# Selective-scan block with resampled feed-forward stage over sixteen feature maps

A Trainium2 kernel in raw Bass, and a series of changes to it. Each change is traced through the code, then its result is given.

Each of 16 samples is cut into 8 chunks of 512 tokens, and a chunk G takes 24 slots; every engine walks the same slots through `run`, calling its unit, its `c_part`, its `a_part` and then the plan rows that are due. The scalar engine makes the decays, the vector engine scans, Pool multiplies by `cs`, and the tensor engine reduces the products into `py` in two halves of four groups. Each half is then added to the `dskip`-scaled `xcs`, gated by `zs`, projected by `out` together with `x1o`, copied to `os_` and stored. Rows of the plan share three PSUM banks `cb` in ring order, and each engine meets a row after its own `LAG`, except that the scalar engine takes `X` and `Z` at its `batch` slot. Counting semaphores order the engines, with thresholds computed from G, from the sample or from a row's place in the plan.

## The inputs

The reference program's inputs, by name, type and shape:

~~~text
x: float32 [16, 64, 64, 96]
L0_conv_W1: float32 [384, 96]
L0_conv_b1: float32 [384]
L0_conv_W2: float32 [96, 384]
L0_conv_b2: float32 [96]
L0_conv_coef: float32 [384, 3]
L1_conv_W_in: float32 [384, 96]
L1_conv_conv_w: float32 [192, 3]
L1_conv_conv_b: float32 [192]
L1_conv_W_x: float32 [38, 192]
L1_conv_W_dt: float32 [192, 6]
L1_conv_b_dt: float32 [192]
L1_conv_A_log: float32 [192, 16]
L1_conv_D: float32 [192]
L1_conv_W_out: float32 [96, 192]
~~~

## The kernel

This version passes the check below. Parts that the changes do not touch are left out, as marked.

~~~python
from contextlib import ExitStack
import numpy as np
import concourse.bass as bass
from concourse import mybir
F32 = mybir.dt.float32
BF16 = mybir.dt.bfloat16
ALU = mybir.AluOpType
ACT = mybir.ActivationFunctionType
NS, HH, WW, C = 16, 64, 64, 96
L = HH * WW
GROUP = 3
HID = 384
NF = HID // 128
GW, GH = 100, 98
NB = GW // 4
BC = 4 * GH
DI, DSTATE, RANK = 192, 16, 6
T = 512
NC8 = L // T
NJ, NQ = DI // 32, DSTATE // 4
NU = NJ * NQ
NG = NU // 3
NHC, NAV, NHS = 6, 8, 6
XB_H = 8
LEAD = 2
RING = 3
BATCH = 8
AT = {
    "pe": dict(pb=1, red=5),
    "act": dict(xn=8, y=(21, 9), d=16, mid=23, batch=BATCH + 6),
    "dve": dict(),
    "pool": dict(u=23, bc=(16, 21), y=(17, 5)),
    "sp": dict(rd=(1, 2, 3, 5), ru=(6, 8, 10, 12), cs=(15, 16, 17, 18), dl=20, du=4, x1=21, out=19),
}
LAG = {"pe": 0, "act": 6, "dve": 3, "pool": 2, "sp": 1}
UNRINGED = ("SLD", "WLD", "DLD")
BATCHED = ("X", "Z", "DBC", "DT")
def s_steps():
    out = []
    for b in range(HH // XB_H):
        out += [("ST", b), ("SA", b), ("SB", b)]
    return out
def w_steps():
    out = []
    for b in range(NB + 3):
        if b < NB:
            out.append(("W_up", b))
        if 1 <= b <= NB:
            out += [("W_f", b - 1, f) for f in range(NF)]
        if b >= 3 and (b % 2 == 0 or b == NB + 2):
            out.append(("W_dn", (b - 3) // 2))
        if 2 <= b <= NB + 1:
            out.append(("W_2", b - 2))
    return out
def d_steps():
    return [(h, k) for k in range(NC8) for h in ("D_lo", "D_hi")]
W_HEAD = 62
OFFSET = {"S": 2, "D": 1}
def even(steps, lo, hi):
    free = [p for p in range(lo, hi + 1) if not BATCH <= p % NU < BATCH + 2]
    return [(free[i * len(free) // len(steps)], st) for i, st in enumerate(steps)]
def mamba_rows(k, z_only=False):
    at = k * NU + BATCH
    x = [] if z_only else [("X", k, 0), ("X", k, 1)]
    rows = [(at, st) for st in x + [("Z", k, 0)]] + [(at + 1, ("Z", k, 1))]
    return rows + ([] if z_only else [(at + 5, ("DBC", k)), (at + 9, ("DT", k, 0)), (at + 9, ("DT", k, 1))])
def stage_rows(s, w_head, w_tail, d):
    rows, w = [], w_steps()
    if s:
        rows += [(0, ("SLD", 0))] + even(s_steps(), 3, 84) + [(90, ("SG1", 0)), (95, ("SG2", 0))]
    if w_head:
        rows += [(91, ("WLD", 0)), (100, ("WG", 0))] + even(w[:2], 100, 103) + even(w[2:W_HEAD], 105, NC8 * NU - 1)
    if w_tail:
        rows += even(w[W_HEAD:], 0, 86)
    if d:
        rows += [(88, ("DLD", 0)), (94, ("DG", 0))] + even(d_steps(), 96, 133) + [(138, ("DG1", 0)), (143, ("DG2", 0))]
    return rows
def padded(rows):
    rows = sorted(rows, key=lambda r: r[0])
    n = sum(st[0] not in UNRINGED for _, st in rows)
    return rows + [(rows[-1][0], ("PAD", i)) for i in range(-n % RING)]
def plan_of(kind):
    rows = stage_rows(kind in ("first", "full"), kind in ("first", "full"), kind in ("first", "full", "tail"),
                      kind in ("first", "full", "tail"))
    for k in range(NC8):
        if kind != "last" or k < NC8 - LEAD:
            rows += mamba_rows(k)
        elif k == NC8 - LEAD:
            rows += mamba_rows(k, True)
        rows.append((k * NU + 11, ("PAD", -1) if kind == "first" and k == 0 else ("OUT", k)))
    if kind == "last":
        rows.append((NC8 * NU + 11, ("OUT", NC8)))
    return padded(rows)
def plan_before():
    rows = [r for r in stage_rows(False, True, False, False) if r[0] > 140]
    for k in (NC8 - 2, NC8 - 1):
        rows += [r for r in mamba_rows(k) if not (k == NC8 - 2 and r[1][0] == "Z")]
    return padded(rows)
def head_before():
    return [st for p, st in stage_rows(True, True, False, False) if 90 <= p <= 140]
def alone(*streams):
    rows = []
    for steps in streams:
        rows += [(i / len(steps), st) for i, st in enumerate(steps)]
    return padded(rows)
def build(nc, A):
    ctx = ExitStack()
    with ctx:
        def sb(name, shape, dt=F32):
            return ctx.enter_context(nc.sbuf_tensor(name, shape, dt))
        def ps(name, shape):
            return ctx.enter_context(nc.psum_tensor(name, shape, F32))
        def sem(name):
            return ctx.enter_context(nc.semaphore(name))
        t1_d = nc.dram_tensor("t1_scratch", [NS, GW, HH * C], F32, kind="Internal").ap()
        v2_d = nc.dram_tensor("v2_scratch", [NS, HH, GW, C], F32, kind="Internal").ap()
        xt_d = nc.dram_tensor("xt_scratch", [NS, C, L], F32, kind="Internal").ap()
        x1_d = nc.dram_tensor("x1_scratch", [NS, C, L], F32, kind="Internal").ap()
        dl_d = nc.dram_tensor("delta_scratch", [2, DI, T], F32, kind="Internal").ap()
        du_d = nc.dram_tensor("deltax_scratch", [2, DI, T], F32, kind="Internal").ap()
        dc_d = nc.dram_tensor("c_scratch", [2, DSTATE, T], F32, kind="Internal").ap()
# ... lines 122 to 186 left out
        w2t = hc[:, 0, 0:NF * C].rearrange("p (f c) -> p f c", f=NF)
        cwb = hs[0:C, 0:2, :].rearrange("p a b -> p (a b)")[:, 0:2 * C * 3]
        winx = hs[0:C, 2, 0:DI]
        sels = hs[0:C, 5, :]
        coef = hs[:, 3, 0:3 * NF].rearrange("p (f k) -> p f k", f=NF)
        fcst = hs[:, 4, 0:NF]
        state = sb("state", [128, NG, 3])
        zero_state = sb("zero_state", [128, 1])
        os_ = sb("os_", [128, 4, C])
        yv = sb("yv", [C, T])
        cb = ps("cb", [128, RING, 512])
        b3 = ps("b3", [128, 3, 512])
        pb = ps("pb", [128, 512])
        py = ps("py", [128, 512])
        ld_w = sem("ld_w")
        sp_passed = sem("sp_passed")
        zset = sem("zset")
        setup_v = sem("setup_v")
        setup_a = sem("setup_a")
# ... lines 206 to 234 left out
        ru_ld = [sem("ru_ld0"), sem("ru_ld1")]
        cs_ld = [sem("cs_ld0"), sem("cs_ld1")]
        pe_b = sem("pe_b")
        act_a = sem("act_a")
        dve_bu = sem("dve_bu")
        dve_h = sem("dve_h")
        pool_st = sem("pool_st")
        pool_hc = sem("pool_hc")
        pe_red = sem("pe_red")
        act_y = sem("act_y")
        act_d = sem("act_d")
        pool_y = sem("pool_y")
        pool_g = sem("pool_g")
        out_st = sem("out_st")
        xtok = A["x"].rearrange("s h w c -> s (h w) c")
        otok = A["out"].rearrange("s h w c -> s (h w) c")
        def tok(ap, s, t0_, n):
            v = ap[bass.ds(s, 1), t0_:t0_ + n, :].rearrange("o t c -> (o t) c")
            return v.rearrange("(i p) c -> p i c", p=128)
        loads = [
            (up_w[:, :, :], A["up_w"]), (up_h[:, :], A["up_h"]), (dn_h[:, :], A["dn_h"]),
            (dn_w[:, :], A["dn_w"]), (ident[:, :], A["ident"]), (gavg[:, :], A["gavg"]),
# ... lines 257 to 274 left out
        N_FREE = len(loads) - 2
        HEAD = w_steps()[:W_HEAD] + [("WLD", 0), ("WG", 0)]
        SETUP_STEPS = 3
        N_SETUP = 12
        BEFORE = [alone([("SLD", 0)] + s_steps() + [("SG1", 0), ("SG2", 0)]),
                  alone([("WLD", 0), ("WG", 0)] + w_steps(), [("SLD", 0)] + s_steps()),
                  alone([("DLD", 0), ("DG", 0)] + d_steps() + [("DG1", 0), ("DG2", 0)], head_before()), plan_before()]
        FIRST, FULL, TAIL, LAST = [plan_of(kind) for kind in ("first", "full", "tail", "last")]
        LOOPS = NS - 2
        def ringed(plan):
            return sum(st[0] not in UNRINGED for _, st in plan)
        UF = ringed(FULL)
# ... lines 287 to 292 left out
        class Steps:
            def __init__(self, plan, base, thirds, s, prev=None, whole_w=False):
                self.plan, self.base, self.thirds, self.s, self.prev = plan, base, thirds, s, prev
                self.whole_w = whole_w
                self.at = {st: i for i, st in enumerate(st for _, st in plan if st[0] not in UNRINGED)}
            def find(self, st, user):
                if st in self.at and (st not in HEAD or user in HEAD or self.whole_w):
                    return self.at[st]
                before = {p: i for i, p in enumerate(p for _, p in self.prev if p[0] not in UNRINGED)}
                return before[st] - len(before)
            def sample(self, st):
                if st[0][0] == "W":
                    return self.s + (2 if st in HEAD and not self.whole_w else 1)
                return self.s + OFFSET[st[0][0]]
            def done(self, i):
                return count(pe_conv, self.base + i + 1)
            def freed(self, i):
                return count(cb_free[i % RING], self.thirds + (i // RING + 1))
            def freed_all(self, steps):
                last = [max([i for i in steps if i % RING == p], default=None) for p in range(RING)]
                return [(cb_free[p], self.freed(i)) for p, i in enumerate(last) if i is not None]
        def run(when, unit_fn, step_fn, a_fn, c_fn):
            def iteration(st, chunks, units, last=False):
                todo = list(st.plan)
                for k in chunks:
                    for n in range(NU):
                        if units and k < NC8:
                            unit_fn(st.s, k, n)
                        c_fn(st, k, n)
                        if not (last and k + LEAD >= NC8):
                            a_fn(st, k, n)
                        while todo and when(todo[0]) <= k * NU + n:
                            step_fn(st, todo.pop(0)[1])
                for _, step in todo:
                    step_fn(st, step)
            for plan, base, s, whole_w in zip(BEFORE[:3], starts, (-2, -1, -1), (False, True, False)):
                st = Steps(plan, base, base // RING, s, None, whole_w)
                for _, step in plan:
                    step_fn(st, step)
            iteration(Steps(BEFORE[3], starts[3], starts[3] // RING, -1, BEFORE[2]), (NC8 - 2, NC8 - 1), False)
            iteration(Steps(FIRST, base_full, base_full // RING, 0, BEFORE[3]), range(NC8), True)
            for s in range(1, LOOPS):
                base = base_full + s * UF
                iteration(Steps(FULL, base, base // RING, s, FULL), range(NC8), True)
            iteration(Steps(TAIL, base_tail, base_tail // RING, NS - 2, FULL), range(NC8), True)
            base = base_tail + ringed(TAIL)
            iteration(Steps(LAST, base, base // RING, NS - 1, TAIL), range(NC8 + 1), True, last=True)
        def count(sm, v):
            return max(v, 0)
        def ahead(s, k):
            return (s, k + LEAD) if k + LEAD < NC8 else (s + 1, k + LEAD - NC8)
        block = ctx.enter_context(nc.Block())
        @block.sync
        def _(sp):
# ... lines 347 to 352 left out
            def load_xb(x, b):
                sp.dma_start(xb[:, b % 2], tok(xtok, x, b * T, T)).then_inc(xb_ld[b % 2], 16)
            def load_t1(w, m):
                src = t1_d[bass.ds(w, 1)].rearrange("o w f -> (o w f)").rearrange(
                    "(i p c) -> p i c", p=128, c=C)[:, 5 * m:5 * m + 5, :]
                sp.dma_start(t1r[:, m % 2], src).then_inc(t1_ld[m % 2], 16)
            def load_rr(d, m):
                src = v2_d[bass.ds(d, 1), 4 * m:4 * m + 4].rearrange("o h w c -> (o h) w c").rearrange(
                    "h w c -> w h c")
                sp.dma_start(rr[:, m % 2], src).then_inc(rr_ld[m % 2], 16)
            def load_xt(d, k):
                src = xt_d[bass.ds(d, 1), :, k * T:(k + 1) * T].rearrange("o c t -> (o c) t")
                sp.dma_start(xt[:, k % 2], src).then_inc(xt_ld[k % 2], 16)
            def step(st, key):
                name, b = key[:2]
                if name in BATCHED or name in ("OUT", "PAD"):
# ... lines 369 to 432 left out
            def load_x1c(s, k):
                for p in range(2):
                    sp.wait_ge(x1_st[p], count(x1_st[p], (s + 1) * 64))
                    sp.sem_inc(sp_passed, 1)
                sp.wait_ge(act_xn, count(act_xn, (s * NC8 + k) * 2))
                sp.sem_inc(sp_passed, 1)
                src = x1_d[bass.ds(s, 1), :, k * T:(k + 1) * T].rearrange("o c t -> (o c) t")
                sp.dma_start(x1c[:, :], src).then_inc(x1c_ld, 16)
            def load_x1o(s, k):
                src = x1_d[bass.ds(s, 1), :, k * T:(k + 1) * T].rearrange("o c t -> (o c) t")
                sp.dma_start(x1o[:, :], src).then_inc(x1o_ld, 16)
            def a_part(st, k, n):
                s2, k2 = ahead(st.s, k)
                G2 = s2 * NC8 + k2
# ... lines 447 to 460 left out
            def c_part(st, k, n):
                G = st.s * NC8 + k
                at = AT["sp"]
                if not ((G < -1 or G + 1 >= NS * NC8)):
                    p = (k + 1) % 2
                    if n == at["du"]:
                        sp.wait_ge(pool_u, count(pool_u, G + 2))
                        sp.sem_inc(sp_passed, 1)
                        sp.dma_start(du_d[p].rearrange("(t p) f -> p t f", p=C), dlt[:, :, :]).then_inc(du_st, 16)
                    if n == at["rd"][0]:
                        sp.wait_ge(dl_st, count(dl_st, (G + 2) * 16))
                        sp.sem_inc(sp_passed, 1)
                        sp.wait_ge(act_a, count(act_a, G * NU))
                        sp.sem_inc(sp_passed, 1)
                    if n == at["ru"][0]:
                        sp.wait_ge(du_st, count(du_st, (G + 2) * 16))
                        sp.sem_inc(sp_passed, 1)
                        sp.wait_ge(dve_bu, count(dve_bu, G * NG))
                        sp.sem_inc(sp_passed, 1)
                    if n == at["cs"][0]:
                        sp.wait_ge(dc_st, count(dc_st, (G + 2) * 16))
                        sp.sem_inc(sp_passed, 1)
                        sp.wait_ge(pool_hc, count(pool_hc, G * NU))
                        sp.sem_inc(sp_passed, 1)
                    for r in range(4):
                        rows = slice(32 * r, 32 * r + 32)
                        if n == at["rd"][r]:
                            sp.dma_start(rep_d[rows, p], dl_d[p].rearrange("(j p) f -> p j f", p=32))\
                                .then_inc(rd_ld[p], 16)
                        if n == at["ru"][r]:
                            sp.dma_start(rep_u[rows, p], du_d[p].rearrange("(j p) f -> p j f", p=32))\
                                .then_inc(ru_ld[p], 16)
                        if n == at["cs"][r]:
                            src = dc_d[p].rearrange("(q r) f -> r q f", r=4)[r].partition_broadcast(32)
                            sp.dma_start(cs[rows, p], src).then_inc(cs_ld[p], 16)
                if n == at["out"] and not (G < 1):
                    i = st.at[("OUT", k)]
                    sp.wait_ge(cb_free[i % RING], st.freed(i))
                    sp.sem_inc(sp_passed, 1)
                    k1, s1 = (k - 1) % NC8, st.s + (k - 1) // NC8
                    sp.dma_start(tok(otok, s1, k1 * T, T), os_[:, :, :]).then_inc(out_st, 16)
                if n == at["out"] and k < NC8 and not (G < 0):
                    load_x1o(st.s, k)
            run(lambda row: row[0] + LAG["sp"], lambda s, k, n: None, step, a_part, c_part)
            sp.wait_ge(out_st, count(out_st, NS * NC8 * 16))
            sp.sem_inc(sp_passed, 1)
            sp.wait_ge(xt_st, count(xt_st, NS * 128))
            sp.sem_inc(sp_passed, 1)
            for p in range(2):
                for ld in (rd_ld, ru_ld, cs_ld):
                    sp.wait_ge(ld[p], count(ld[p], NS * NC8 // 2 * 64))
                    sp.sem_inc(sp_passed, 1)
        @block.tensor
        def _(pe):
            pe.wait_ge(ld_w, count(ld_w, 16 * len(loads)))
            pe.wait_ge(setup_v, count(setup_v, 5))
            for f in range(NF):
# ... lines 518 to 524 left out
            pe.wait_ge(setup_a, count(setup_a, 2))
            def step(st, key):
                if key[0] in UNRINGED:
                    return
# ... lines 529 to 555 left out
                elif name in ("SG1", "DG1"):
                    v = int(name == "DG1")
                    pe.wait_ge(dve_d if v else dve_s, count(dve_d if v else dve_s, x * (5 if v else 4) + 1 + v))
                    mm = pe.matmul(bank[0:C, 0:1], gavg[:, :], mv[:, v, 0:1], start=True, stop=True)
                elif name in ("SG2", "DG2"):
                    v = int(name == "DG2")
                    pe.wait_ge(dve_d if v else dve_s, count(dve_d if v else dve_s, x * (5 if v else 4) + 3 + v))
                    mm = pe.matmul(bank[0:C, 0:1], gavg[:, :], vv[:, v:v + 1], start=True, stop=True)
                elif name == "WG":
# ... lines 565 to 608 left out
            def batched(st, key, bank):
# ... lines 610 to 612 left out
                if name == "X":
                    t = key[2]
                    pe.wait_ge(act_xn, count(act_xn, G2 * 2 + 2))
                    for tap in range(3):
                        mm = pe.matmul(bank[0:C, :], wtap[:, tap, t, :], xn[:, k2 % 2, tap:tap + T],
                                       start=(tap == 0), stop=(tap == 2))
                    return mm
                if name == "Z":
                    t = key[2]
                    return pe.matmul(bank[0:C, :], winz[:, C * t:C * t + C], xn[:, (k + 1) % 2, 2:T + 2],
                                     start=True, stop=True)
                if name == "DBC":
                    for t in range(2):
                        mm = pe.matmul(bank[:, :], wx[:, t, :], xcs[:, k2 % 4, t, :], start=(t == 0), stop=(t == 1))
                    return mm
                t = key[2]
                rows = slice(32 + 64 * t, 32 + 64 * t + RANK)
                return pe.matmul(bank[0:C, :], wdt[rows, C * t:C * t + C], dbc[rows, :], start=True, stop=True)
            def out(st, k, bank):
                G = st.s * NC8 + k
                p = (k - 1) % 4
                pe.wait_ge(pool_g, count(pool_g, G * 2))
                pe.wait_ge(x1o_ld, count(x1o_ld, G * 16))
                for b in range(4):
                    tb = slice(128 * b, 128 * b + 128)
                    o = bank[:, C * b:C * b + C]
                    for t in range(2):
                        pe.matmul(o, xcs[:, p, t, tb], wo[:, t, :], start=(t == 0), stop=False)
                    mm = pe.matmul(o, x1o[:, tb], ident[0:C, 0:C], start=False, stop=True)
                return mm
            def spread_b(G, k, g):
                if g == 0:
                    pe.wait_ge(pool_bc, count(pool_bc, G * 2 + 2))
                pe.wait_ge(dve_bu, count(dve_bu, G * NG + g))
                pe.matmul(pb[:, :], selb[:, g % NQ, :], bc3[:, k % 4, :], start=True, stop=True).then_inc(pe_b, 1)
            def reduce(s, k, g):
                G = s * NC8 + k
                hf, q = g // NQ, g % NQ
                pe.wait_ge(pool_hc, count(pool_hc, G * NU + 3 * g + 3))
                if q == 0:
                    pe.wait_ge(act_y, count(act_y, G * 2 + hf))
                for j in range(3):
                    mm = pe.matmul(py[32 * j:32 * j + 32, :], rsel[:, :], hc[:, (3 * g + j) % NHC, :],
                                   start=(q == 0), stop=(q == NQ - 1), skip_group_check=True)
                mm.then_inc(pe_red, 1)
            def unit(s, k, n):
                G = s * NC8 + k
                if G == 0 and n == 0:
                    spread_b(G, k, 0)
                if n % 3 == AT["pe"]["pb"]:
                    if n // 3 + 1 < NG:
                        spread_b(G, k, n // 3 + 1)
                    elif not (G + 1 == NS * NC8):
                        spread_b(G + 1, k + 1, 0)
                if n % 3 == AT["pe"]["red"] % 3 and n >= AT["pe"]["red"]:
                    reduce(s, k, (n - AT["pe"]["red"]) // 3)
            def c_part(st, k, n):
                G = st.s * NC8 + k
                late = n + NU - AT["pe"]["red"]
                if late < NU and late % 3 == 0 and not (G < 1):
                    reduce(st.s + (k - 1) // NC8, (k - 1) % NC8, late // 3)
            run(lambda row: row[0], unit, step, lambda st, k, n: None, c_part)
        @block.scalar
        def _(act):
            act.wait_ge(ld_w, count(ld_w, 16 * len(loads)))
            act.activation(nega[:, :, :], nega[:, :, :], ACT.Exp).then_inc(setup_a, 1)
            act.activation(selb[:, :, :].rearrange("p q m -> p (q m)"), sels, ACT.Copy).then_inc(setup_a, 1)
            act.wait_ge(setup_v, count(setup_v, N_SETUP))
            def step(st, key):
# ... lines 682 to 690 left out
                if name == "OUT":
                    G = st.s * NC8 + b
                    act.wait_ge(out_st, count(out_st, (G - 1) * 16))
                    act.wait_ge(pe_conv, st.done(i))
                    act.activation(os_[:, :, :].rearrange("p b c -> p (b c)"), bank[:, 0:4 * C], ACT.Copy).then_inc(fr, 1)
                    return
                x = st.sample(key)
# ... lines 698 to 716 left out
                if out is not None:
                    act.wait_ge(pe_conv, st.done(i))
                    act.activation(out, src, ACT.Copy).then_inc(fr, 1)
                elif name == "W_f":
                    f = key[2]
# ... lines 722 to 737 left out
            def batched(st, key, i):
                name, k = key[:2]
                s2, k2 = ahead(st.s, k)
                G2 = s2 * NC8 + k2
                bank = cb[0:C, i % RING, :]
                full = cb[:, i % RING, :]
                fr = cb_free[i % RING]
                if name == "X":
                    t = key[2]
                    act.wait_ge(pe_conv, st.done(i))
                    act.activation(xcs[:, k2 % 4, t, :], bank, ACT.Silu, bias=tapb[:, t:t + 1]).then_inc(fr, 1)
                elif name == "Z":
                    t = key[2]
                    act.wait_ge(pool_g, count(pool_g, (G2 - LEAD) * 2))
                    act.wait_ge(pe_conv, st.done(i))
                    act.activation(zs[:, (k + 1) % 2, t, :], bank, ACT.Silu).then_inc(fr, 1)
                elif name == "DBC":
                    act.wait_ge(dc_st, count(dc_st, G2 * 16))
                    act.wait_ge(pe_conv, st.done(i))
                    act.wait_ge(pool_bc, count(pool_bc, G2 * 2))
                    act.activation(bc3[0:DSTATE, k2 % 4, :], full[0:DSTATE, :], ACT.Copy).then_inc(act_hi, 1)
                    act.activation(dbc[:, :], full, ACT.Copy).then_inc(fr, 1)
                else:
                    t = key[2]
                    act.wait_ge(du_st, count(du_st, G2 * 16))
                    act.wait_ge(pe_conv, st.done(i))
                    act.activation(dlt[:, t, :], bank, ACT.Softplus, bias=bdt[:, t:t + 1]).then_inc(fr, 1)
            def unit(s, k, n):
                G = s * NC8 + k
                j = 3 * (n // 12) + n % 3
                q = n // 3 % NQ
                if n == 0:
                    act.wait_ge(rd_ld[k % 2], count(rd_ld[k % 2], s * (4 * 64) + (k // 2 + 1) * 64))
                act.wait_ge(dve_h, count(dve_h, G * NU + n + 1 - NAV))
                act.activation(av[:, n % NAV, :], rep_d[:, k % 2, j, :], ACT.Exp, scale=nega[:, q, j:j + 1])\
                    .then_inc(act_a, 1)
            def a_part(st, k, n):
                if n == AT["act"]["mid"]:
                    s2, k2 = ahead(st.s, k)
                    act.wait_ge(pool_bc, count(pool_bc, (s2 * NC8 + k2) * 2 + 1))
                    act.activation(bc3[64:64 + DSTATE, k2 % 4, :], dbc[64:64 + DSTATE, :], ACT.Copy).then_inc(act_mid, 1)
                if n != AT["act"]["xn"]:
                    return
                s2, k2 = ahead(st.s, k)
                G2 = s2 * NC8 + k2
                if k2 == 0:
                    act.wait_ge(dve_d, count(dve_d, s2 * 5 + 5))
                    act.wait_ge(pool_d, count(pool_d, s2 + 1))
                    act.activation(gna[:, :], gn1[:, :], ACT.Copy).then_inc(act_gn, 1)
                    act.wait_ge(act_gn, count(act_gn, s2 + 1))
                act.wait_ge(act_xn, count(act_xn, G2 * 2))
                act.activation(xn[:, k2 % 2, 0:2], zero2[:, :] if k2 == 0 else xn[:, (k2 - 1) % 2, T:T + 2], ACT.Copy)\
                    .then_inc(act_xn, 1)
                act.wait_ge(x1c_ld, count(x1c_ld, (G2 + 1) * 16))
                act.activation(xn[:, k2 % 2, 2:T + 2], x1c[:, :], ACT.Identity,
                               bias=gna[:, 1:2], scale=gna[:, 0:1]).then_inc(act_xn, 1)
            def when(row):
                if row[1][0] in ("X", "Z"):
                    return row[1][1] * NU + AT["act"]["batch"]
                return row[0] + LAG["act"]
            def c_part(st, k, n):
                if n == AT["act"]["d"] and 0 <= st.s * NC8 + k + 1 < NS * NC8:
                    for hf in range(2):
                        xc = xcs[:, (k + 1) % 4, hf, :]
                        act.wait_ge(pool_u, count(pool_u, st.s * NC8 + k + 2))
                        act.activation(xc, xc, ACT.Copy, scale=dskip[:, hf:hf + 1]).then_inc(act_d, 1)
                G = st.s * NC8 + k - (AT["act"]["y"].index(n) if n in AT["act"]["y"] else 0)
                if n in AT["act"]["y"] and not (G < 0) and not (n == AT["act"]["y"][0] and k == NC8):
                    hf = AT["act"]["y"].index(n)
                    act.wait_ge(pool_y, count(pool_y, G * 2 + hf))
                    act.wait_ge(pe_red, count(pe_red, G * NG + (hf + 1) * NQ))
                    act.activation(yv[:, :], py[0:C, :], ACT.Copy).then_inc(act_y, 1)
            run(when, unit, step, a_part, c_part)
        @block.vector
        def _(dve):
            dve.memset(wx[:, :, :], 0.0).then_inc(zset, 1)
            dve.memset(bc3[:, :, :], 0.0).then_inc(zset, 1)
            dve.memset(mhalf[:, :], -0.5)
            dve.memset(zero_state[:, :], 0.0)
            dve.memset(zero2[:, :], 0.0).then_inc(zset, 1)
            dve.wait_ge(ld_w, count(ld_w, 16 * len(loads)))
            n_set = [0]
            def setup(ins):
                n_set[0] += 1
                ins.then_inc(setup_v, 1)
                dve.wait_ge(setup_v, count(setup_v, n_set[0]))
# ... lines 824 to 835 left out
            dve.tensor_copy(wlin[:, :], cb[0:C, 0, 0:C]).then_inc(cb_free[0], 1)
            dve.tensor_tensor(cbase[:, :], cb[0:C, 1, 0:1], b2t[:, :], ALU.add).then_inc(cb_free[1], 1)
            dve.tensor_copy(spare[:, 2:3], cb[0:C, 2, 0:1]).then_inc(cb_free[2], 1)
            assert n_set[0] == N_SETUP
            def step(st, key):
                name, b = key[:2]
                if name in ("SLD", "WLD") or name in BATCHED or name == "OUT":
                    return
                if name == "DLD":
                    x = st.sample(key)
                    dve.wait_ge(dve_w, count(dve_w, x * 2 + 2))
                    dve.scalar_tensor_tensor(out=wtot[:, :], in0=wlin[:, :], scalar=gnd[:, 0:1], in1=ident[0:C, 0:C],
                                             op0=ALU.mult, op1=ALU.add).then_inc(dve_d, 1)
                    return
                i = st.at[key]
# ... lines 851 to 864 left out
                elif name in ("SG1", "DG1"):
# ... lines 866 to 872 left out
                    dve.scalar_tensor_tensor(out=vv[:, v:v + 1], in0=dm[:, v:v + 1], scalar=dm[:, v:v + 1],
                                             in1=mv[:, v, 1:2], op0=ALU.mult, op1=ALU.add).then_inc(sm, 1)
                elif name in ("SG2", "DG2"):
                    v = int(name == "DG2")
                    sm, pl, gn = (dve_d, pool_d, gn1) if v else (dve_s, pool_s, gnx)
                    dve.wait_ge(pe_conv, st.done(i))
                    dve.tensor_scalar(ve[:, v:v + 1], bank[0:C, 0:1], 1e-5, None, ALU.add).then_inc(fr, 1)
                    dve.wait_ge(pl, count(pl, x + 1))
                    dve.scalar_tensor_tensor(out=gn[:, 1:2], in0=mg[:, v:v + 1], scalar=-1.0, in1=gn[:, 0:1],
                                             op0=ALU.mult, op1=ALU.mult).then_inc(sm, 1)
                elif name == "WG":
                    dve.wait_ge(dve_s, count(dve_s, x * 4 + 4))
                    dve.wait_ge(pe_conv, st.done(i))
                    dve.tensor_scalar(w1a[:, :], w1t[:, :], gnx[:, 0:1], None, ALU.mult).then_inc(dve_w, 1)
                    dve.tensor_copy(gnd[:, :], gnx[:, :]).then_inc(dve_w, 1)
                    dve.tensor_tensor(b1a[:, :], bank[:, 0:NF], b1t[:, :], ALU.add).then_inc(fr, 1)
                elif name == "DG":
                    dve.wait_ge(pe_conv, st.done(i))
                    dve.tensor_tensor(cst[:, :], bank[0:C, 0:1], cbase[:, :], ALU.add).then_inc(fr, 1)
                elif name == "D_hi":
                    for bank_free, n_free in st.freed_all([i, st.find(("D_lo", b), key)]):
# ... lines 894 to 899 left out
            def unit(s, k, n):
                G = s * NC8 + k
# ... lines 902 to 904 left out
                if n % 3 == 0:
                    dve.wait_ge(pe_b, count(pe_b, G * NG + g + 1))
                    dve.wait_ge(dve_h, count(dve_h, G * NU + n))
                    dve.tensor_tensor(b3[:, :, :], rep_u[:, k % 2, 3 * hf:3 * hf + 3, :],
                                      pb[:, None, :].broadcast_to([128, 3, T]), ALU.mult).then_inc(dve_bu, 1)
                    dve.wait_ge(pool_st, count(pool_st, G * NG + g + 1 - NHS // 3))
                    dve.wait_ge(dve_bu, count(dve_bu, G * NG + g + 1))
                dve.wait_ge(act_a, count(act_a, G * NU + n + 1))
                start = state[:, g, n % 3:n % 3 + 1] if k > 0 else zero_state[:, 0:1]
                dve.tensor_tensor_scan(hs[:, n % NHS, :], av[:, n % NAV, :], b3[:, n % 3, :], start, ALU.mult, ALU.add)\
                    .then_inc(dve_h, 1)
            run(lambda row: row[0] + LAG["dve"], unit, step, lambda st, k, n: None, lambda st, k, n: None)
        @block.gpsimd
        def _(pool):
            pool.wait_ge(zset, count(zset, 3))
            def step(st, key):
                if key[0] in ("SG2", "DG2"):
                    v = int(key[0] == "DG2")
                    x = st.sample(key)
                    i = st.at[key]
                    pool.wait_ge(cb_free[i % RING], st.freed(i))
                    if v:
                        pool.wait_ge(act_gn, count(act_gn, x))
                    gn = gn1 if v else gnx
                    pool.tensor_tensor(gn[:, 0:1], ve[:, v:v + 1], mhalf[:, :], ALU.pow)\
                        .then_inc(pool_d if v else pool_s, 1)
            def unit(s, k, n):
                G = s * NC8 + k
                g = n // 3
                if n == 0:
                    pool.wait_ge(cs_ld[k % 2], count(cs_ld[k % 2], s * (4 * 64) + (k // 2 + 1) * 64))
                if n % 3 == 0:
                    pool.wait_ge(pe_red, count(pe_red, G * NG + g + 1 - NHC // 3))
                pool.wait_ge(dve_h, count(dve_h, G * NU + n + 1))
                pool.tensor_tensor(hc[:, n % NHC, :], hs[:, n % NHS, :], cs[:, k % 2, g % NQ, :], ALU.mult)\
                    .then_inc(pool_hc, 1)
                if n % 3 == 2:
                    pool.tensor_copy(state[:, g, :], hs[:, n % NHS - 2:n % NHS + 1, T - 1]).then_inc(pool_st, 1)
            def a_part(st, k, n):
                if n in AT["pool"]["bc"]:
                    s2, k2 = ahead(st.s, k)
                    G2 = s2 * NC8 + k2
                    if st.s >= 0:
                        pool.wait_ge(pool_hc, count(pool_hc, (G2 - LEAD) * NU + n + 1))
                    else:
                        pool.wait_ge(pool_s, count(pool_s, 2))
                        pool.wait_ge(pool_u, count(pool_u, G2))
                    if n == AT["pool"]["bc"][0]:
                        i = st.at[("DBC", k)]
                        pool.wait_ge(cb_free[i % RING], st.freed(i))
                        pool.tensor_tensor(dbc[64:64 + DSTATE, :], dbc[0:DSTATE, :], bc3[0:DSTATE, k2 % 4, :], ALU.subtract)\
                            .then_inc(pool_bc, 1)
                    else:
                        pool.wait_ge(act_mid, count(act_mid, G2 + 1))
                        pool.tensor_tensor(bc3[32:32 + DSTATE, k2 % 4, :], dbc[64:64 + DSTATE, :],
                                           bc3[64:64 + DSTATE, k2 % 4, :], ALU.subtract).then_inc(pool_bc, 1)
                    pool.wait_ge(pool_bc, count(pool_bc, G2 * 2 + 1 + AT["pool"]["bc"].index(n)))
                if n == AT["pool"]["u"]:
                    s2, k2 = ahead(st.s, k)
                    G2 = s2 * NC8 + k2
                    pool.wait_ge(dl_st, count(dl_st, (G2 + 1) * 16))
                    pool.tensor_tensor(dlt[:, :, :], dlt[:, :, :], xcs[:, k2 % 4], ALU.mult).then_inc(pool_u, 1)
            def c_part(st, k, n):
                if n not in AT["pool"]["y"]:
                    return
                hf = AT["pool"]["y"].index(n)
                G = st.s * NC8 + k - hf
                if G < 0 or (hf == 0 and k == NC8):
                    return
                xc = xcs[:, G % 4, hf, :]
                pool.wait_ge(act_d, count(act_d, G * 2 + 2))
                pool.wait_ge(act_y, count(act_y, G * 2 + hf + 1))
                pool.tensor_tensor(xc, xc, yv[:, :], ALU.add).then_inc(pool_y, 1)
                pool.wait_ge(pool_y, count(pool_y, G * 2 + hf + 1))
                pool.tensor_tensor(xc, xc, zs[:, G % 2, hf, :], ALU.mult).then_inc(pool_g, 1)
            run(lambda row: row[0] + LAG["pool"], unit, step, a_part, c_part)
def resampling():
    k = np.arange(-31, 32)
    def up(n):
        j, w = np.arange(n)[:, None], np.arange(64)[None, :]
        a = np.exp(2j * np.pi * k * (j / n - w / 64)[..., None]).sum(-1).real
        return (a + 2 * np.cos(2 * np.pi * 32 * j / n) * (-1.0) ** w) / 64
    def down(n):
        i, j = np.arange(64)[:, None], np.arange(n)[None, :]
        a = np.exp(2j * np.pi * k * (i / 64 - j / n)[..., None]).sum(-1).real
        return (a + np.cos(2 * np.pi * 32 * j / n) * (-1.0) ** i) / n
    up_w = np.zeros((128, 2, GW), np.float32)
    up_h = np.zeros((128, 2 * GH), np.float32)
    for r in range(2):
        up_w[64 * r:64 * r + 64, r] = up(GW).T
        up_h[64 * r:64 * r + 64, GH * r:GH * r + GH] = up(GH).T
    dn_w = np.zeros((GW, 96), np.float32)
    dn_w[:, 0:64] = down(GW).T
    return up_w, up_h, down(GH).T.astype(np.float32), dn_w
def selectors():
    sel = np.zeros((96, 2 * NQ, 128), np.float32)
    for q in range(2 * NQ):
        for m in range(128):
            for part in range(3):
                sel[32 * part + 4 * q + m // 32, q, m] = 1
    rsel = np.tile(np.eye(32, dtype=np.float32), (4, 1))
    return sel.reshape(96, -1), rsel
def kernel(**inputs):
# ... lines 1008 to 1028 left out
    aps = {k[3:]: nc.dram_tensor(k, a.shape, mybir.dt.from_np(a.dtype), kind="ExternalInput").ap()
           for k, a in arrays.items()}
    aps["out"] = nc.dram_tensor("out", (NS, HH, WW, C), F32, kind="ExternalOutput").ap()
# ... lines 1032 to 1035 left out
~~~

## The check

Each version is built for the chip and then run in the instruction-level simulator with its race detector on. The run must end, and the outputs must be finite and agree with the reference within bounds. A version can fail by a data race (a PSUM bank conflict among them), a semaphore race, a deadlock, NaN or inf, wrong values, a read of memory that it has not written, or a refusal by the build. The simulator fills memory that was never written with NaN and refuses most reads of bytes that still belong to an earlier tile.

## Change 1, to the kernel above

~~~diff
--- before.py
+++ after.py
@@ -87,9 +87,9 @@
             rows += mamba_rows(k)
         elif k == NC8 - LEAD:
             rows += mamba_rows(k, True)
-        rows.append((k * NU + 11, ("PAD", -1) if kind == "first" and k == 0 else ("OUT", k)))
+        rows.append((k * NU + 7, ("PAD", -1) if kind == "first" and k == 0 else ("OUT", k)))
     if kind == "last":
-        rows.append((NC8 * NU + 11, ("OUT", NC8)))
+        rows.append((NC8 * NU + 7, ("OUT", NC8)))
     return padded(rows)
 def plan_before():
     rows = [r for r in stage_rows(False, True, False, False) if r[0] > 140]
~~~

The change moves each output projection's row in the plan from slot 11 to slot 7 of its chunk, ahead of the X and Z rows. Two things are to be checked: whether `pool_g` can reach `G * 2` while the tensor queue stands at `out`, and whether every engine fills and frees the `cb` slots in one agreed order with `OUT` before `X` and `Z`.

`LAG["pe"]` is 0, so the tensor queue meets `out` at slot 7 and waits for `pool_g` at 2G. Pool's last gate of chunk G-1 stands at its slot 5 and needs `act_d` and `act_y` at 2G. The scaling of chunk G-1 was issued at scalar slot 16 of chunk G-2. The second `py` copy, scalar slot 9, needs `pe_red` at 8G, and group 7 of chunk G-1 is reduced in the tensor `c_part` at n = 2. Scalar unit 9 needs `dve_h` at 24G+2, and Pool unit 5 needs it at 24G+6; these use groups 0 and 1, spread at slots 22 and 1. All of it is queued ahead of `out`.

Every engine pops `todo` from the front of one sorted plan. `even` leaves slots 8 and 9 free, so `OUT` takes index i, the two `X` rows i+1 and i+2, and the first `Z` i+3, on the bank of `OUT`. The scalar engine takes `OUT` at 7+6 = 13 and `X` and `Z` at 14. Its units through 14 need `dve_h` at 24G+7, groups 0 to 2, spread by tensor slot 4, so these units need no tensor work behind `out`. Its `out_st` threshold, 16(G-1), counts stores issued by slot 19 of chunk G-1. The bank is freed in plan order.

Verdict: it passes the check.

Result: the version passed the check.

## Change 2, on top of change 1

~~~diff
--- before.py
+++ after.py
@@ -27,10 +27,10 @@
 BATCH = 8
 AT = {
     "pe": dict(pb=1, red=5),
-    "act": dict(xn=8, y=(21, 9), d=16, mid=23, batch=BATCH + 6),
+    "act": dict(xn=8, y=(20, 8), d=16, mid=23, batch=BATCH + 6),
     "dve": dict(),
     "pool": dict(u=23, bc=(16, 21), y=(17, 5)),
-    "sp": dict(rd=(1, 2, 3, 5), ru=(6, 8, 10, 12), cs=(15, 16, 17, 18), dl=20, du=4, x1=21, out=19),
+    "sp": dict(rd=(1, 2, 3, 5), ru=(6, 8, 10, 12), cs=(15, 16, 17, 18), dl=20, du=4, x1=21, out=14),
 }
 LAG = {"pe": 0, "act": 6, "dve": 3, "pool": 2, "sp": 1}
 UNRINGED = ("SLD", "WLD", "DLD")
@@ -796,7 +796,7 @@
                     return row[1][1] * NU + AT["act"]["batch"]
                 return row[0] + LAG["act"]
             def c_part(st, k, n):
-                if n == AT["act"]["d"] and 0 <= st.s * NC8 + k + 1 < NS * NC8:
+                if n == AT["act"]["d"] and st.s * NC8 + k + 1 < NS * NC8:
                     for hf in range(2):
                         xc = xcs[:, (k + 1) % 4, hf, :]
                         act.wait_ge(pool_u, count(pool_u, st.s * NC8 + k + 2))
~~~

The change moves the scalar engine's `py` copies and the output store to earlier slots and drops the lower bound from the guard on the `dskip` scaling. Two things are to be checked: whether the scaling runs only on `xcs` slots already written and keeps `act_d` in step with the Pool waits, and whether the store at slot 14 waits only for work that can finish.

`run` executes the last prologue with s = -1 over chunks `(NC8 - 2, NC8 - 1)`, and `c_fn` is called there too. At k = 6 and slot 16 the guard computes -8+6+1 = -1, which is below `NS * NC8`, so the body now runs. It picks `xcs[:, (k + 1) % 4, hf, :]`, slot 3. Its wait is `pool_u` at -8+6+2 = 0, met at once. `X` of row 6 writes `k2` = 0 and `X` of row 7 writes `k2` = 1; slot 3 belongs to `k2` = 3, row 1 of the first sample. The activation therefore reads a slot that no `X` row has filled. It would also raise `act_d` by two, leaving Pool's `act_d` waits one chunk early, but the first of those waits comes later, at slot 17 of chunk 0.

The store at slot 14 waits for the bank of `OUT`, row 7, which the scalar engine takes at slot 13. The `cs` loads that now stand behind this wait serve chunk G+1. The store can go ahead; the scaling reads unwritten memory in the prologue, before any store.

Verdict: it reads memory that it has not written, or goes out of bounds.

Result: the version read memory that it had not written, or went out of bounds.

~~~text
RuntimeError: Attempt to read data for sbuf tensor xcs (id: 60) accessed memory that's uninitialized
~~~

## Change 3, to the kernel above

~~~diff
--- before.py
+++ after.py
@@ -25,15 +25,16 @@
 LEAD = 2
 RING = 3
 BATCH = 8
+OUT_AT = 20
 AT = {
     "pe": dict(pb=1, red=5),
-    "act": dict(xn=8, y=(21, 9), d=16, mid=23, batch=BATCH + 6),
+    "act": dict(xn=8, y=(18, 6), d=13, mid=23, batch=16),
     "dve": dict(),
-    "pool": dict(u=23, bc=(16, 21), y=(17, 5)),
-    "sp": dict(rd=(1, 2, 3, 5), ru=(6, 8, 10, 12), cs=(15, 16, 17, 18), dl=20, du=4, x1=21, out=19),
+    "pool": dict(u=23, bc=(17, 20), y=(18, 9)),
+    "sp": dict(rd=(1, 2, 3, 4), ru=(7, 9, 11, 13), cs=(15, 16, 17, 18), dl=20, du=3, x1=19, out=23),
 }
-LAG = {"pe": 0, "act": 6, "dve": 3, "pool": 2, "sp": 1}
-UNRINGED = ("SLD", "WLD", "DLD")
+LAG = {"pe": 0, "act": 4, "dve": 2, "pool": 1, "sp": 1}
+UNRINGED = ("SLD", "WLD", "DLD", "DW", "WARM")
 BATCHED = ("X", "Z", "DBC", "DT")
 def s_steps():
     out = []
@@ -54,34 +55,78 @@
     return out
 def d_steps():
     return [(h, k) for k in range(NC8) for h in ("D_lo", "D_hi")]
-W_HEAD = 62
+W_HEAD = 72
+S_LAST, W_FIRST, W_LAST, D_FIRST, D_LAST = 86, 106, 91, 101, 136
+X_AT, Z_AT, DBC_AT, DT_AT = (10, 7), (11, 11), 15, 18
+KEEP_FREE = tuple(range(9, 11))
+PE_US = {"ST": 0.45, "SA": 0.70, "SB": 0.70, "W_up": 0.70, "W_f": 0.71, "W_2": 2.10, "W_dn": 0.75, "D_lo": 1.20, "D_hi": 1.20,
+         "X": 2.72, "Z": 0.92, "DBC": 1.82, "DT": 0.50, "OUT": 2.70, "WARM": 0.215}
+PE_PB, PE_RED = 0.22, 1.00
+WARM_TO = 4.8
+DW_AT = 60
 OFFSET = {"S": 2, "D": 1}
 def even(steps, lo, hi):
-    free = [p for p in range(lo, hi + 1) if not BATCH <= p % NU < BATCH + 2]
+    free = [p for p in range(lo, hi + 1) if p % NU not in KEEP_FREE]
     return [(free[i * len(free) // len(steps)], st) for i, st in enumerate(steps)]
+def loads(lo, hi, rows):
+    load = {}
+    for p in range(lo, hi + 1):
+        load[p] = PE_PB * (p % 3 == AT["pe"]["pb"]) + PE_RED * ((p - AT["pe"]["red"]) % 3 == 0)
+    for p, st in rows:
+        if lo <= p <= hi:
+            load[p] += PE_US.get(st[0], 0.2)
+    return load
+def level(steps, lo, hi, rows):
+    load = loads(lo, hi, rows)
+    groups = {}
+    for p in range(lo, hi + 1):
+        groups.setdefault((p - 1) // 3, []).append(p)
+    for limit in range(300, 1200, 5):
+        out, todo = [], list(steps)
+        for slots in groups.values():
+            room = limit / 100 * len(slots) / 3 - sum(load[p] for p in slots)
+            share = room / len(slots)
+            for i, p in enumerate(slots):
+                while (todo and p % NU not in KEEP_FREE and room >= PE_US[todo[0][0]] / 2
+                       and room > share * (len(slots) - 1 - i)):
+                    room -= PE_US[todo[0][0]]
+                    out.append((p, todo.pop(0)))
+        if not todo:
+            return out
+    raise ValueError("the steps find no place")
+def warm(rows):
+    load = loads(0, NC8 * NU - 1, rows)
+    out = []
+    for p in range(3, NC8 * NU, 3):
+        short = WARM_TO - load[p] - load[p - 1] - load[p - 2]
+        out += [(p, ("WARM", p, i)) for i in range(int(short / PE_US["WARM"]))]
+    return out
 def mamba_rows(k, z_only=False):
-    at = k * NU + BATCH
-    x = [] if z_only else [("X", k, 0), ("X", k, 1)]
-    rows = [(at, st) for st in x + [("Z", k, 0)]] + [(at + 1, ("Z", k, 1))]
-    return rows + ([] if z_only else [(at + 5, ("DBC", k)), (at + 9, ("DT", k, 0)), (at + 9, ("DT", k, 1))])
-def stage_rows(s, w_head, w_tail, d):
+    at = k * NU
+    rows = [(at + Z_AT[t], ("Z", k, t)) for t in range(2)]
+    if not z_only:
+        rows += [(at + X_AT[t], ("X", k, t)) for t in range(2)] + [(at + DBC_AT, ("DBC", k))]
+        rows += [(at + DT_AT, ("DT", k, t)) for t in range(2)]
+    return rows
+def stage_rows(s, w_head, w_tail, d, beside=()):
     rows, w = [], w_steps()
     if s:
-        rows += [(0, ("SLD", 0))] + even(s_steps(), 3, 84) + [(90, ("SG1", 0)), (95, ("SG2", 0))]
+        rows += [(0, ("SLD", 0))] + even(s_steps(), 3, S_LAST) + [(S_LAST + 5, ("SG1", 0)), (S_LAST + 10, ("SG2", 0))]
+    if d:
+        rows += [(DW_AT, ("DW", 0)), (D_FIRST - 6, ("DLD", 0)), (D_FIRST - 2, ("DG", 0))] + even(d_steps(), D_FIRST, D_LAST)
+        rows += [(D_LAST + 5, ("DG1", 0)), (D_LAST + 10, ("DG2", 0))]
+    if w_tail:
+        rows += level(w[W_HEAD:], 0, W_LAST, rows + list(beside))
     if w_head:
-        rows += [(91, ("WLD", 0)), (100, ("WG", 0))] + even(w[:2], 100, 103) + even(w[2:W_HEAD], 105, NC8 * NU - 1)
-    if w_tail:
-        rows += even(w[W_HEAD:], 0, 86)
-    if d:
-        rows += [(88, ("DLD", 0)), (94, ("DG", 0))] + even(d_steps(), 96, 133) + [(138, ("DG1", 0)), (143, ("DG2", 0))]
+        rows += [(S_LAST + 4, ("WLD", 0)), (W_FIRST - 3, ("WG", 0))] + even(w[:2], W_FIRST - 8, W_FIRST - 6)
+        rows += level(w[2:W_HEAD], W_FIRST, NC8 * NU - 1, rows + list(beside))
     return rows
 def padded(rows):
     rows = sorted(rows, key=lambda r: r[0])
     n = sum(st[0] not in UNRINGED for _, st in rows)
     return rows + [(rows[-1][0], ("PAD", i)) for i in range(-n % RING)]
 def plan_of(kind):
-    rows = stage_rows(kind in ("first", "full"), kind in ("first", "full"), kind in ("first", "full", "tail"),
-                      kind in ("first", "full", "tail"))
+    rows = []
     for k in range(NC8):
         if kind != "last" or k < NC8 - LEAD:
             rows += mamba_rows(k)
~~~

The change retimes the engines' slots and lags, adds load-levelling helpers and new step names, and starts `plan_of` from an empty row list. Two things are to be checked: whether the plans from `plan_of` hold every S, W and D step whose `x1_st`, `dve_d` and `pool_d` counts are waited for, and whether Pool's waits in `a_part` at slots 17 and 20 can be met.

`plan_of` now starts at `rows = []`, and its loop adds only `mamba_rows` and `OUT` or `PAD` rows. Pool raises `pool_d` only in a `DG2` step, and the prologue holds one, in `BEFORE[2]`. At chunk 6 of the first sample the scalar `a_part` has `s2` = 1 and waits for `pool_d` at 2. That wait can never be met. It stands at slot 8 of chunk 6, however, and an earlier fault is met first.

At slot 17 of chunk 0 Pool's unit issues its multiply, which raises `pool_hc` to 18, and since 17 % 3 is 2 it then issues `pool.tensor_copy(state[:, g, :]` over 128 partitions, which raises only `pool_st`. `a_part` waits for `pool_hc` at 17+1 = 18, so the copy is not covered. The subtract that follows takes `dbc[0:DSTATE, :]`, the partitions of core 0, and writes partitions 64 to 79, those of core 4. By the Trainium skill, "GPSIMD Engine Reference", consecutive Pool instructions are no barrier between cores. Core 4 can still be writing its share of `state` while the subtract writes there. Slot 20 has the same remainder.

Verdict: it fails with a data race.

Result: the version failed with a data race.

~~~text
RaceCondition: Serialization hazard (Pool instruction with Q7 core 4 writing SBUF partitions 64-79 then Pool instruction with Q7 core 0 writing SBUF partitions 64-79): the earlier instruction is Pool instruction #38 and engine Pool is only synchronized with Pool instructions through #37 when the current instruction issues; two Q7 cores both reading, or both writing, the same 16 SBUF partitions at the same time can corrupt data and hang the Pool engine (seen on trn2 hardware). Make the Pool engine wait for the earlier instruction's completion before it issues the current one.
Earlier instruction:
I-44054 :  PL TensorCopy out=[dt.float32@state_set+15:[[24, 128], [1, 3]]] in=[dt.float32@hs_set+2047:[[3072, 128], [512, 3]]]  update:S[pool_st]++1
Current instruction:
[cut]
~~~

## Change 4, on top of change 1

~~~diff
--- before.py
+++ after.py
@@ -631,7 +631,7 @@
             def out(st, k, bank):
                 G = st.s * NC8 + k
                 p = (k - 1) % 4
-                pe.wait_ge(pool_g, count(pool_g, G * 2))
+                pe.wait_ge(pool_y, count(pool_y, G))
                 pe.wait_ge(x1o_ld, count(x1o_ld, G * 16))
                 for b in range(4):
                     tb = slice(128 * b, 128 * b + 128)
~~~

The change makes the output projection, now at slot 7, wait for `pool_y` at `G` in place of `pool_g` at `G * 2`. Two things are to be checked: whether `pool_y` at `G` covers both halves of the previous chunk, and whether the Pool multiply by `zs` into `xcs` is complete before `out` reads that slot.

Pool's `c_part` raises `pool_y` once per half, so two per chunk, and the second half of chunk G-1 is increment 2G. At G = 1 the threshold of `out` is 1, which is the add of half 0 of chunk 0, issued at Pool slot 17 of that chunk. The add of half 1 of chunk 0 is issued at Pool slot 5 of chunk 1. The threshold covers one half only.

The multiply by `zs` follows each add and raises `pool_g`, which `out` no longer waits for. The latest remaining tie to Pool is `reduce` at tensor slot 5, which waits for `pool_hc` at 24+3 = 27, the multiply of unit 2 in chunk 1. Pool issues that unit at slot 2, behind both instructions of half 0 and ahead of both instructions of half 1. At slot 7 `out` starts: p is 0, and its matmul with t = 1 reads `xcs[:, p, t, tb]` while nothing orders it after the add of half 1, let alone the multiply. Pool writes that half of `xcs` unsynchronised with the tensor read.

Verdict: it fails with a data race.

Result: the version failed with a data race.

~~~text
RaceCondition: Single-core race (core 0)
READ(xcs) without proper synchronization with prior op WRITE(xcs) which is Pool instruction #60, but this READ is only synchronized with Pool instructions through #54.
Prior Instruction I-68553 :  PL TensorTensor wait:S[act_y]>=2 out=[dt.float32@xcs_set+512:[[4096, 96], [1, 512]]] in=[dt.float32@xcs_set+512:[[4096, 96], [1, 512]], dt.float32@yv_set:[[512, 96], [1, 512]]] op=AluOpType.add  update:S[pool_y]++1
Current Instruction I-12186 :  PE Matmult out=[dt.float32@cb_set+512:[[1536, 128], [1, 96]]] in=[dt.float32@wo_set+96:[[192, 96], [1, 96]], dt.float32@xcs_set+512:[[4096, 96], [1, 128]]] start_tensor_calc=False stop_tensor_calc=False tile_size=(128, 128) tile_position=(0, 0) 
~~~

## Change 5, to the kernel above

~~~diff
--- before.py
+++ after.py
@@ -631,7 +631,7 @@
             def out(st, k, bank):
                 G = st.s * NC8 + k
                 p = (k - 1) % 4
-                pe.wait_ge(pool_g, count(pool_g, G * 2))
+                pe.wait_ge(pool_y, count(pool_y, G))
                 pe.wait_ge(x1o_ld, count(x1o_ld, G * 16))
                 for b in range(4):
                     tb = slice(128 * b, 128 * b + 128)
~~~

The change makes the output projection at slot 11 wait for `pool_y` at `G` in place of `pool_g` at `G * 2`. Two things are to be checked: whether the gated values of `xcs` are in place for both halves when `out` reads them, and whether the increments of `pool_y` per chunk match a threshold of `G`.

While k is below 8, the tensor unit at slot 11 runs `reduce` for group 2 ahead of the `OUT` row. It waits for `pool_hc` at 24G+9, Pool unit 8, which is queued behind the gates at Pool slot 5; the Trainium skill, "TensorE: Matmul & The Clock Gate", gives GPSIMD strict FIFO per core, so both halves are in place. The last iteration also has k = 8, where `if units and k < NC8` calls no unit. There the only tensor wait on Pool before `OUT` is in the `c_part` reduce at n = 2, for `pool_hc` at 127*24+24 = 3072, unit 23 of chunk 127. The add and the multiply of half 1 of chunk 127 come at slot 5 of k = 8, behind that unit.

`pool_y` rises twice per chunk, so at G = 128 the threshold 128 was reached with the second half of chunk 63, and the add in question is increment 256. `out` reads `xcs` slot (8-1) % 4 = 3 with t = 1 at once. Pool's add waits for `act_y` at 256, which rests on `pe_red` at 1024, a reduce ahead of `out`. The tensor read and the Pool write are unordered.

Verdict: it fails with a data race.

Result: the version failed with a data race.

~~~text
RaceCondition: Single-core race (core 0)
WRITE(xcs) without proper synchronization with prior op READ(xcs) which is PE instruction #16562, but this WRITE is only synchronized with PE instructions through #16560.
Prior Instruction I-37547 :  PE Matmult out=[dt.float32@cb_set+512:[[1536, 128], [1, 96]]] in=[dt.float32@wo_set+96:[[192, 96], [1, 96]], dt.float32@xcs_set+3584:[[4096, 96], [1, 128]]] start_tensor_calc=False stop_tensor_calc=False tile_size=(128, 128) tile_position=(0, 0) 
Current Instruction I-79475 :  PL TensorTensor wait:S[act_y]>=256 out=[dt.float32@xcs_set+3584:[[4096, 96], [1, 512]]] in=[dt.float32@xcs_set+3584:[[4096, 96], [1, 512]], dt.float32@yv_set:[[512, 96], [1, 512]]] op=AluOpType.add  update:S[pool_y]++1
~~~

## Change 6, to the kernel above

~~~diff
--- before.py
+++ after.py
@@ -748,7 +748,7 @@
                     act.activation(xcs[:, k2 % 4, t, :], bank, ACT.Silu, bias=tapb[:, t:t + 1]).then_inc(fr, 1)
                 elif name == "Z":
                     t = key[2]
-                    act.wait_ge(pool_g, count(pool_g, (G2 - LEAD) * 2))
+                    act.wait_ge(pool_y, count(pool_y, G2 - LEAD))
                     act.wait_ge(pe_conv, st.done(i))
                     act.activation(zs[:, (k + 1) % 2, t, :], bank, ACT.Silu).then_inc(fr, 1)
                 elif name == "DBC":
~~~

The change makes the scalar engine's Z step wait for `pool_y` at `G2 - LEAD` in place of `pool_g` at twice that count. Two things are to be checked: whether Pool's multiplies have finished reading a `zs` slot before Z overwrites it, and whether the count of `pool_y` increments per chunk makes that threshold name the intended chunk.

`Z` of row k writes `zs[:, (k + 1) % 2, t, :]`, and the last reader of that slot is Pool's multiply for chunk G-1. At k = 1 of the first sample the slot is 0, read for chunk 0: half 0 at Pool slot 17 of chunk 0, half 1 at Pool slot 5 of chunk 1. The new wait asks for `pool_y` at 1, the add of half 0. The scalar engine also waits for `pe_conv`, the `Z` matmul of t = 1 at tensor row 9. Ahead of it the tensor queue waited in `reduce` at slot 8 for `pool_hc` at 24+6 = 30, Pool unit 5. In slot 5 Pool issues its unit before `c_part`, so the add and the multiply of half 1 come after that increment. Nothing orders the read of half 1 before the scalar write.

`pool_y` rises twice per chunk, so chunk G-1 ends at increment 2G, while the threshold is G. Each increment also marks the add, ahead of the multiply that reads `zs`. The threshold does not name the multiply of half 1 of chunk G-1, and `Z` with t = 1 overwrites `zs` while Pool can still be reading it.

Verdict: it fails with a data race.

Result: the version failed with a data race.

~~~text
RaceCondition: Single-core race (core 0)
WRITE(zs) without proper synchronization with prior op READ(zs) which is Pool instruction #61, but this WRITE is only synchronized with Pool instructions through #58.
Prior Instruction I-68646 :  PL TensorTensor wait:S[pool_y]>=2 out=[dt.float32@xcs_set+512:[[4096, 96], [1, 512]]] in=[dt.float32@xcs_set+512:[[4096, 96], [1, 512]], dt.float32@zs_set+512:[[2048, 96], [1, 512]]] op=AluOpType.mult  update:S[pool_g]++1
Current Instruction I-38469 : ACT Activation wait:S[pe_conv]>=344 out=[dt.float32@zs_set+512:[[2048, 96], [1, 512]]] in=[dt.float32@cb_set+512:[[1536, 96], [1, 512]], 0, 1, 0] func=ActivationFunctionType.Silu  update:S[cb_free1]++1
~~~
